# A change to a kernel

A Trainium2 kernel in raw Bass. Each change is traced through the code before it is run; then its result is given, and at the end why.

## The inputs

From the reference program:

~~~python
kernel_name = 'mk_flamingo_gated_d4_seqx_r8_2b45c0'
~~~

The reference program's inputs, by name, type and shape:

~~~text
x: float32 [32, 64, 128]
ctx_1024: float32 [32, 64, 128]
fside_BxS2_0: float32 [32, 64]
itok_BxS2_0_7: int32 [32, 64]
mask_BxS2_fk1: float32 [32, 64]
mask_BxS2_bf0: bool [32, 64]
g_xattn: float32 [4]
g_ffn: float32 [4]
L0_xattn_ptb_gamma: float32 [128]
L0_xattn_W_fused: float32 [128, 2176]
L0_xattn_W_attn_out: float32 [1024, 128]
L0_xattn_W_ff_out: float32 [512, 128]
L0_xattn_ca_gamma: float32 [128]
L0_xattn_ca_ctx_gamma: float32 [128]
L0_xattn_W_q: float32 [128, 1024]
L0_xattn_W_kv: float32 [128, 128]
L0_xattn_W_out: float32 [1024, 128]
L0_ffn_w_q: float32 [1024, 128]
L0_ffn_w_k: float32 [256, 128]
L0_ffn_w_v: float32 [256, 128]
L0_ffn_w_o: float32 [128, 1024]
L0_ffn_g1: float32 [128]
L0_ffn_g2: float32 [128]
L0_ffn_w_gate: float32 [8, 128]
L0_ffn_w1: float32 [8, 448, 128]
L0_ffn_w3: float32 [8, 448, 128]
L0_ffn_w2: float32 [8, 128, 448]
L1_xattn_Wq: float32 [128, 1024]
L1_xattn_Wkv: float32 [128, 2048]
L1_xattn_Wo: float32 [1024, 128]
L1_xattn_bo: float32 [128]
L1_ffn_W_router: float32 [8, 128]
L1_ffn_b_router: float32 [8]
L1_ffn_experts_inter: float32 [8, 128, 512]
L1_ffn_experts_out: float32 [8, 512, 128]
L2_xattn_Wq: float32 [128, 128]
L2_xattn_bq: float32 [128]
L2_xattn_Wk: float32 [128, 128]
L2_xattn_bk: float32 [128]
L2_xattn_Wv: float32 [128, 128]
L2_xattn_bv: float32 [128]
L2_xattn_Wo: float32 [128, 128]
L2_xattn_bo: float32 [128]
L2_ffn_w_r1: float32 [128, 32]
L2_ffn_b_r1: float32 [32]
L2_ffn_w_r2: float32 [32, 8]
L2_ffn_b_r2: float32 [8]
L2_ffn_w_h1: float32 [128, 32]
L2_ffn_b_h1: float32 [32]
L2_ffn_w_h2: float32 [32, 1]
L2_ffn_b_h2: float32 [1]
L2_ffn_expert_w1: float32 [8, 256, 64]
L2_ffn_expert_b1: float32 [8, 64]
L2_ffn_expert_w2: float32 [8, 64, 384]
L2_ffn_expert_b2: float32 [8, 384]
L2_ffn_w_s1: float32 [256, 64]
L2_ffn_b_s1: float32 [64]
L2_ffn_w_s2: float32 [64, 384]
L2_ffn_b_s2: float32 [384]
L2_ffn_shared_weight: float32 []
L2_ffn_w_f1: float32 [128, 256]
L2_ffn_b_f1: float32 [256]
L2_ffn_w_f2: float32 [256, 128]
L2_ffn_b_f2: float32 [128]
L2_ffn_integration_weight: float32 [128]
L2_ffn_mu: float32 [128]
L3_xattn_Wq: float32 [128, 128]
L3_xattn_Wk_b: float32 [8, 128, 128]
L3_xattn_Wv_b: float32 [8, 128, 128]
L3_xattn_Wo: float32 [128, 128]
L3_xattn_bo: float32 [128]
L3_ffn_w1: float32 [512, 128]
L3_ffn_w2: float32 [128, 512]
~~~

## The kernel

This version passes the check below. Parts that the changes do not touch are left out, as marked.

~~~python
from contextlib import ExitStack
import concourse.bass as bass
from concourse import mybir
import numpy as np
ALU = mybir.AluOpType
ACT = mybir.ActivationFunctionType
AX = mybir.AxisListType
F32 = mybir.dt.float32
BF16 = mybir.dt.bfloat16
I32 = mybir.dt.int32
U8 = mybir.dt.uint8
P = 128
D = 128
B, S = 32, 64
TILE_B = P // S
NT = B // TILE_B
H = 16
E = 8
NEG = -1.0e30
GROUP = 4
NG = NT // GROUP
GT = GROUP * P
def some(count):
    return not isinstance(count, int) or count > 0
class Own:
    def __init__(self, eng, sem):
        self.eng, self.sem, self.n = eng, sem, 0
    def one(self):
        self.n += 1
        return 1
    def restart(self):
        if self.n:
            self.eng.wait_ge(self.sem, self.n)
            self.eng.sem_clear(self.sem)
            self.n = 0
class Machine:
    pass
# ... lines 38 to 49 stand in the diff
        if own:
            own.restart()
    for n in range(-2, 2):
# ... lines 53 to 62 left out
        self.sem, self.base = sem, 0
def attention(m, a):
    ev = m.ev
# ... lines 66 to 79 left out
    mx = m.mx[:, 0:nh].rearrange("q (c p) -> q c p", p=2)
# ... lines 81 to 226 left out
    def act(s):
        own = Own(s, m.own_act)
        def keep_input(t):
            s.wait_ge(ev["x_turned"].sem, ev["x_turned"].base + t + 1)
            if a.ctx != "none":
                s.activation(m.cT[:, :], m.TPS[:, 128:256], ACT.Copy if a.c_gain is None else ACT.Identity,
                             scale=1.0 if a.c_gain is None else a.c_gain)
            s.activation(m.xT[:, :], m.TPS[:, 0:128], ACT.Copy if a.x_gain is None else ACT.Identity,
                         scale=1.0 if a.x_gain is None else a.x_gain).then_inc(ev["xT"].sem, 1)
        def step(n, u, on):
# ... lines 237 to 267 left out
            if on[1]:
# ... lines 269 to 274 left out
                s.activation(m.PROB[:, 0:nb * 128], m.PROB[:, 0:nb * 128], ACT.Exp, scale=a.scale).then_inc(ev["exped"].sem, 1)
        pipeline(s, own, step)
    def dve(v):
        own = Own(v, m.own_dve)
        def step(n, u, on):
# ... lines 280 to 284 left out
            if on[1]:
# ... lines 286 to 297 left out
                if a.mask:
                    v.tensor_tensor(Pv, PSv, a.mask(t).to_broadcast([128, nb, 2, S]), ALU.add).then_inc(own.sem, own.one())
                    v.wait_ge(own.sem, own.n)
                    v.tensor_reduce(mx, Pv, AX.X, ALU.max).then_inc(own.sem, own.one())
                    v.wait_ge(own.sem, own.n)
                    ins = v.tensor_tensor(Pv, Pv, bk(mx), ALU.subtract)
                else:
                    v.tensor_reduce(mx, PSv, AX.X, ALU.max).then_inc(own.sem, own.one())
# ... lines 306 to 308 left out
            if on[1]:
                t = n + 1
                v.wait_ge(ev["exped"].sem, ev["exped"].base + t + 1)
                v.tensor_reduce(rs, Pv, AX.X, ALU.add).then_inc(own.sem, own.one())
                v.wait_ge(own.sem, own.n)
                if a.rowscale:
                    v.reciprocal(rs, rs).then_inc(own.sem, own.one())
                    v.wait_ge(own.sem, own.n)
                    ins = v.tensor_scalar(rs, rs, a.rowscale(t), None, ALU.mult)
# ... lines 318 to 323 stand in the diff
                a.finish(v, own, n).then_inc(ev["done"].sem, 1)
        pipeline(v, own, step)
    def pool(g):
        def step(n, u, on):
            if on[1]:
                t = n + 1
                if a.pool_front:
                    a.pool_front(g, t, 1 - u)
                g.wait_ge(ev["rinv"].sem, ev["rinv"].base + t + 1)
                g.tensor_tensor(Pv, Pv, bk(rs), ALU.mult).then_inc(ev["probs"].sem, 1)
        pipeline(g, None, step)
    def sp(q):
        if a.ctx == "load":
            def step(n, u, on):
                if on[2]:
# ... lines 339 to 341 left out
                    src = m.ctx_tiles[bass.ds(t, 1), :, :].rearrange("a p d -> (a p) d")
                    q.dma_start(m.cx[:, u, :], src).then_inc(m.cx_loaded[u], 16)
# ... lines 344 to 347 left out
def narrow_attention(m, a):
    ev = m.ev
# ... lines 350 to 353 left out
    mx = m.mx[:, 0:16].rearrange("q (c p) -> q c p", p=2)
# ... lines 355 to 358 left out
    def wide(ap):
        return ap.unsqueeze(3).to_broadcast([128, 8, 2, S])
    def v_block(u, b, c):
        at = ((2 * u + b) * 8 + c) * 32
        return m.VP[:, at:at + 32]
    def spread_v(put, bank, u):
        for b in range(2):
            for h in range(2):
                at = (2 * u + b) * 256 + 8 * h
                dst = m.VP[64 * h:64 * h + 64, at:at + 256].rearrange("p (c x) -> p c x", c=8)[:, :, 0:8]
                ins = put(dst, bank[64 * b:64 * b + 64, 64 * h:64 * h + 64].rearrange("p (c x) -> p c x", c=8), h, b)
        return ins
    def pe(p):
        def step(n, u, on):
# ... lines 373 to 413 left out
            if on[0]:
# ... lines 415 to 420 left out
                for g in range(2):
                    for b in range(2):
                        for c in range(4):
                            at = g * P + 64 * b
# ... lines 425 to 468 left out
    def dve(v):
        own = Own(v, m.own_dve)
        v.memset(m.VP[:, :], 0.0).then_inc(own.sem, own.one())
        own.restart()
        def step(n, u, on):
# ... lines 474 to 478 left out
            if on[1]:
# ... lines 480 to 486 left out
                src = pr if a.mask else PSv
# ... lines 488 to 507 left out
    def pool(g):
        def step(n, u, on):
            if on[2]:
                g.wait_ge(ev["kept1"].sem, ev["kept1"].base + n + 3)
                g.tensor_tensor(m.KT8[:, :, :], m.KB[:, :].unsqueeze(1).to_broadcast([P, 8, P]),
                                m.own_dims[:, :].unsqueeze(2).to_broadcast([P, 8, P]), ALU.mult)\
                    .then_inc(ev["heads_split"].sem, 1)
            if on[1]:
                g.wait_ge(ev["rinv"].sem, ev["rinv"].base + n + 2)
                g.tensor_tensor(prob(1 - u), prob(1 - u), wide(rs), ALU.mult).then_inc(ev["probs"].sem, 1)
        pipeline(g, None, step)
    def sp(q):
        def step(n, u, on):
            if on[2]:
# ... lines 522 to 524 left out
                src = m.ctx_tiles[bass.ds(t, 1), :, :].rearrange("a p d -> (a p) d")
# ... lines 526 to 542 left out
        before=(q[:, None] < q[None, :]).astype(np.float32),
# ... lines 544 to 553 left out
def program(nc, t, out, stop=99):
    m = Machine()
    ctx = ExitStack()
    with ctx:
        def sb(name, shape, dt=F32, stack=ctx):
            return stack.enter_context(nc.sbuf_tensor(name, shape, dt))
        class Arena:
            def __init__(self, name, floats):
                self.buf, self.at, self.floats = sb(name, [P, floats]), 0, floats
            def cut(self, shape):
                n = int(np.prod(shape[1:]))
                assert self.at + n <= self.floats, (self.at, n)
                ap = self.buf[0:shape[0], self.at:self.at + n]
                self.at += n
                if len(shape) == 2:
                    return ap
                names = "abcd"[:len(shape) - 1]
                return ap.rearrange("p (%s) -> p %s" % (" ".join(names), " ".join(names)),
                                    **{k: v for k, v in zip(names, shape[1:])})
            def again(self):
                self.at = 0
        def ps(name, shape):
            return ctx.enter_context(nc.psum_tensor(name, shape, F32))
        def sem(name):
            return ctx.enter_context(nc.semaphore(name))
        X = m.X = sb("X", [P, NT * D])
        XIN = m.XIN = sb("XIN", [P, NT * D])
        table = {name: sb("table_" + name, [P, CONST[name].shape[1]]) for name in ON_CHIP}
        m.ident, m.causal, m.before, m.ones = table["ident"], table["causal"], table["before"], table["ones"]
# ... lines 583 to 598 left out
        m.mx = sb("mx", [P, H])
        m.rs = sb("rs", [P, H])
        m.TPS = ps("TPS", [P, 512])
        m.RING = ps("RING", [P, 1024])
        m.PS = ps("PS", [P, 1024])
# ... lines 604 to 609 left out
        m.ev = {n: Event(sem(n)) for n in names}
        ev = m.ev
        m.own_act, m.own_dve, m.own_pool = sem("own_act"), sem("own_dve"), sem("own_pool")
        m.cx_loaded = [sem("even_context_loaded"), sem("odd_context_loaded")]
        s_const, s_x, s_ready = sem("constants_loaded"), sem("x_loaded"), sem("setup_done")
        s_var, s_rstd = sem("variance_ready"), sem("rstd_ready")
        s_stored = sem("stored")
        m.weights = {}
        prog = dict(pe=[], act=[], dve=[], pool=[], sp=[])
# ... lines 619 to 622 left out
        def load(group, pairs):
            s = sem("loaded_" + group)
            m.weights[group] = (s, 16 * len(pairs))
            def f(q):
                for dst, src in pairs:
                    q.dma_start(dst, src, allow_slow_non_contiguous=True).then_inc(s, 16)
            prog["sp"].append(f)
        def loaded(eng, group):
            s, n = m.weights[group]
            eng.wait_ge(s, n)
        m.loaded = loaded
# ... lines 634 to 660 left out
        def statistics(src, mv, rstd, eps, rms=False):
            k = m.nvar = m.nvar + 1
            def dve(v):
                own = Own(v, m.own_dve)
                for i in range(NT):
                    v.bn_stats(m.st[:, i, :], src[:, i * D:(i + 1) * D]).then_inc(own.sem, own.one())
# ... lines 667 to 678 left out
            def pool(g):
                g.wait_ge(s_var, k)
                g.tensor_tensor(rstd[:, :], rstd[:, :], m.mhalf[:, :], ALU.pow).then_inc(s_rstd, 1)
            prog["dve"].append(dve)
            prog["pool"].append(pool)
        def norm_to_xin():
            def dve(v):
# ... lines 686 to 688 left out
                v.tensor_tensor(y3, x3, m.mv[:, :, 0:1].to_broadcast([P, NT, D]), ALU.subtract).then_inc(own.sem, own.one())
                v.wait_ge(own.sem, own.n)
                v.tensor_tensor(y3, y3, m.rstd[:, :].unsqueeze(2).to_broadcast([P, NT, D]), ALU.mult).then_inc(own.sem, own.one())
# ... lines 692 to 715 left out
            return f
        def q_keep(j):
# ... lines 718 to 724 stand in the diff
        Wq0 = RB.cut([P, 1024])
        Wkv0 = RB.cut([P, 128])
        Wo0 = RB.cut([P, 8, D])
# ... lines 728 to 730 left out
        m.VW = m.V[:, :, :, :].rearrange("p u b w -> p u (b w)")[:, :, 0:256].rearrange("p u (k d) -> p u k d", d=D)
        m.QW = m.QT[:, :, :].rearrange("p c q -> p (c q)")
# ... lines 733 to 743 stand in the diff
        load("layer0_cross", [(Wq0[:, :], t["L0_xattn_W_q"]), (Wkv0[:, :], t["L0_xattn_W_kv"]),
# ... lines 745 to 750 stand in the diff
        statistics(XIN, m.mv, m.rstd, 1e-5)
        prog["pe"].append(lambda p: loaded(p, "layer0_fused"))
        def mqa_kv(w, src, k0):
            def f(p, bank, i, u):
                for h in range(2):
                    p.matmul(bank[64 * h:64 * h + 64, 0:P], w[:, k0:k0 + 64], src[:, :], start=True, stop=True)
# ... lines 757 to 776 left out
        def finish_into_x(gate):
            def f(v, own, i):
                return v.scalar_tensor_tensor(tile_of(X, i), m.OPS[:, 0:128], m.tg[:, gate:gate + 1], tile_of(X, i),
                                              ALU.mult, ALU.add)
            return f
        def normalise(src):
            def f(v, own, i, u):
                norm_tile(v, m.xn[:, u, :], src, i, mv2, m.rstd).then_inc(ev["xn"].sem, 1)
            return f
        def normalise_both(v, own, i, u):
            norm_tile(v, m.cx[:, u, :], m.CTX, i, cmv2, m.crstd)
            norm_tile(v, m.xn[:, u, :], XIN, i, mv2, m.rstd).then_inc(ev["xn"].sem, 1)
        def causal_mask(i):
            return m.causal[:, :].unsqueeze(1).unsqueeze(1)
        run(Attention(extra=["gate_tanhed"], x_gain=m.gains[:, 0:1], mask=causal_mask, scale=64 ** -0.5,
# ... lines 792 to 795 left out
                 q_ready=["kept0", "kept1", "kept2"], v_ready=["kept2"], w_out=Wao,
                 more_out=lambda u: [(UT[:, u, c, :], Wffo[:, c, :]) for c in range(4)],
# ... lines 798 to 804 stand in the diff
            run(Attention(ctx="normed", x_gain=m.gains[:, 1:2], c_gain=m.gains[:, 2:3], scale=64 ** -0.5,
# ... lines 806 to 830 stand in the diff
            n = m.n_turned = m.n_turned + 1
            bank = m.PTP[:, (n % 2) * 512:(n % 2) * 512 + 512]
            def pe(p):
                if some(n - 2):
                    p.wait_ge(s_kept_w, n - 2)
                for k, src in enumerate(sources):
                    ins = p.transpose(bank[0:cols, k * rows:(k + 1) * rows], src, m.ident[0:rows, 0:rows])
                ins.then_inc(s_turned, 1)
            def act(s):
                s.wait_ge(s_turned, n)
                s.activation(dst[0], dst[1](bank[0:cols, 0:rows * len(sources)]), ACT.Copy).then_inc(s_kept_w, 1)
            prog["pe"].append(pe)
            prog["act"].append(act)
# ... lines 844 to 894 stand in the diff
            if stop >= 4:
                RB.again()
                Wq1 = RB.cut([P, 1024])
# ... lines 898 to 912 stand in the diff
                turn([small[:, k + i, :] for i in range(4)], (wqT[:, k * P:(k + 4) * P], lambda b: b))
# ... lines 914 to 920 stand in the diff
                s.wait_ge(s_kept_w, n_q)
                a4 = wqT[:, :].rearrange("p (h r d) -> p h r d", h=8, r=2)
                b4 = wqrT[:, :].rearrange("p (h r d) -> p h r d", h=8, r=2)
                s.activation(b4[:, :, 0, :], a4[:, :, 1, :], ACT.Copy, scale=-1.0).then_inc(s_rotated, 1)
# ... lines 925 to 951 stand in the diff
                    turn([st2[:, el, par * F0 + c * KF:par * F0 + (c + 1) * KF] for c in range(CF)],
                         (dst.rearrange("f a c q -> f c a q"),
                          lambda b: b.rearrange("f (c a q) -> f c a q", c=CF, a=2)), cols=KF)
            kept_weights()
            statistics(X, m.mv, m.rstd, 1e-5)
# ... lines 957 to 973 left out
            def kv_keep(v, bank, i, u, own):
                mx, mn, sc, ri, bs = [qp[:, k, 0:4] for k in range(5)]
                b3 = bank.rearrange("p (k d) -> p k d", d=D)
                v.tensor_reduce(mx, b3, AX.X, ALU.max).then_inc(own.sem, own.one())
                v.tensor_reduce(mn, b3, AX.X, ALU.min).then_inc(own.sem, own.one())
                v.wait_ge(own.sem, own.n)
                v.tensor_tensor(sc, mx, mn, ALU.subtract).then_inc(own.sem, own.one())
                v.wait_ge(own.sem, own.n)
                v.tensor_scalar(sc, sc, 1e-5, 1.0 / 15.0, ALU.max, ALU.mult).then_inc(own.sem, own.one())
                v.wait_ge(own.sem, own.n)
                v.reciprocal(ri, sc).then_inc(own.sem, own.one())
                v.wait_ge(own.sem, own.n)
                v.tensor_tensor(bs, mn, ri, ALU.mult).then_inc(own.sem, own.one())
# ... lines 987 to 990 left out
                v.tensor_scalar(bs, bs, MAGIC, MAGIC, ALU.add, ALU.subtract).then_inc(own.sem, own.one())
                v.wait_ge(own.sem, own.n)
                v.tensor_scalar(bs, bs, 0.0, -15.0, ALU.min, ALU.max).then_inc(own.sem, own.one())
                v.wait_ge(own.sem, own.n)
                v.tensor_scalar(mx, bs, MAGIC, None, ALU.add).then_inc(own.sem, own.one())
                v.tensor_scalar(mn, bs, MAGIC + 15.0, None, ALU.add).then_inc(own.sem, own.one())
# ... lines 997 to 1001 left out
                for k in range(4):
                    dst = m.KN[:, k * P:(k + 1) * P] if k < 2 else m.VW[:, u, k - 2, :]
# ... lines 1004 to 1029 left out
            run(Attention(heads="wide", extra=["kT", "knat", "k_turned", "q_turned_by_pos"],
# ... lines 1031 to 1037 left out
                     normalise=scaled(XIN), finish=finish_into_xin))
# ... lines 1039 to 1050 left out
        def routing(w_router, gain, norm, bias=None, hidden=None):
# ... lines 1052 to 1077 left out
            def act(s):
                for g in range(NG):
                    s.wait_ge(s_r["turned"], base + g + 1)
                    s.activation(XT[:, g * GT:(g + 1) * GT], banks[g], ACT.Copy if gain is None else ACT.Identity,
                                 scale=1.0 if gain is None else gain).then_inc(s_r["T"], 1)
# ... lines 1083 to 1103 left out
        def norm_rms(v, dst, i):
# ... lines 1105 to 1107 left out
        def softmax_and_ranks():
            k = m.n_rt = m.n_rt + 1
            lg, pr = by_tile(LG[:, :]), by_tile(PR[:, :])
            def wide(x):
                return x.unsqueeze(2).to_broadcast([P, NT, E])
            def dve(v):
                own = Own(v, m.own_dve)
                v.tensor_reduce(rt[:, 0, :], lg, AX.X, ALU.max).then_inc(own.sem, own.one())
                v.wait_ge(own.sem, own.n)
                v.tensor_tensor(lg, lg, wide(rt[:, 0, :]), ALU.subtract).then_inc(s_rt_ready, 1)
                v.wait_ge(s_rt_exped, k)
                v.tensor_reduce(rt[:, 1, :], lg, AX.X, ALU.add).then_inc(own.sem, own.one())
                v.wait_ge(own.sem, own.n)
                v.reciprocal(rt[:, 1, :], rt[:, 1, :]).then_inc(own.sem, own.one())
                v.wait_ge(own.sem, own.n)
                v.tensor_tensor(pr, lg, wide(rt[:, 1, :]), ALU.mult).then_inc(own.sem, own.one())
# ... lines 1124 to 1137 left out
                v.tensor_reduce(by_tile(RW[:, :]), above, AX.X, ALU.add).then_inc(own.sem, own.one())
# ... lines 1139 to 1149 left out
        def top2_weights(normed):
            def dve(v):
# ... lines 1152 to 1156 left out
                if normed:
                    v.tensor_reduce(rt[:, 2, :], by_tile(RW[:, :]), AX.X, ALU.add).then_inc(own.sem, own.one())
                    v.wait_ge(own.sem, own.n)
                    v.reciprocal(rt[:, 2, :], rt[:, 2, :]).then_inc(own.sem, own.one())
                    v.wait_ge(own.sem, own.n)
                    v.tensor_tensor(by_tile(RW[:, :]), by_tile(RW[:, :]),
                                             rt[:, 2, :].unsqueeze(2).to_broadcast([P, NT, E]), ALU.mult).then_inc(own.sem, own.one())
# ... lines 1164 to 1169 stand in the diff
            v.memset(rt[:, 2, :], 0.0).then_inc(ev["group_done"].sem, 1)
            v.memset(rt[:, 3, :], 0.0).then_inc(ev["group_turned"].sem, 1)
            v.wait_ge(ev["group_done"].sem, 1)
# ... lines 1173 to 1182 stand in the diff
                        j = 32 * g + 4 * e + c
                        if not (e == 0 and c < 2):
                            if w_gate is not None:
# ... lines 1186 to 1194 stand in the diff
                    if e == 0:
                        p.wait_ge(ev["group_done"].sem, base["group_done"] + g)
# ... lines 1197 to 1204 left out
                def turn(g):
                    p.wait_ge(ev["group_normed"].sem, base["group_normed"] + g + 1)
                    for i in range(GROUP):
                        ins = p.transpose(m.TPS[:, i * P:(i + 1) * P], XG[:, i, :], m.ident[:, :])
                    ins.then_inc(ev["group_turned"].sem, 1)
                def group(g, last=False):
                    p.wait_ge(ev["group_T"].sem, base["group_T"] + g + 1)
                    up(g, 0)
                    for e in range(E):
                        if e + 1 < E:
                            up(g, e + 1)
                        if e == E - 2 and not last:
                            turn(g + 1)
                        down(g, e)
                turn(0)
                with p.Fori(0, NG - 1) as g:
                    group(g)
                group(NG - 1, True)
            def act(s):
# ... lines 1224 to 1230 stand in the diff
                            j = 32 * g + 4 * e + c
# ... lines 1232 to 1238 stand in the diff
                        keep_turned(g + 1)
                keep_turned(0)
                with s.Fori(0, NG - 1) as g:
                    group(g)
                group(NG - 1, True)
            def dve(v):
                own = Own(v, m.own_dve)
                acc = m.ACC
                def add(g, e):
                    v.wait_ge(ev["down"].sem, base["down"] + 8 * g + e + 1)
                    for i in range(GROUP):
                        scalar = RW[:, bass.ds((4 * g + i) * E + e, 1)]
                        src = m.PTP[:, (e % 2) * 512 + i * P:(e % 2) * 512 + (i + 1) * P]
# ... lines 1252 to 1257 left out
                def normalise_group(g):
                    for i in range(GROUP):
                        ins = norm(v, XG[:, i, :], 4 * g + i)
                    ins.then_inc(ev["group_normed"].sem, 1)
                def group(g, last=False):
                    for e in range(E):
                        if w_gate is not None:
# ... lines 1265 to 1272 stand in the diff
                            v.wait_ge(ev["group_turned"].sem, base["group_turned"] + g + 1)
                            normalise_group(g + 1)
                    add(g, E - 1)
                    a2 = acc.rearrange("p i d -> p (i d)")
                    if residual is not None:
                        v.tensor_tensor(a2, a2, tile_of(residual, g, GT), ALU.add).then_inc(own.sem, own.one())
                        v.wait_ge(own.sem, own.n)
                    v.scalar_tensor_tensor(tile_of(X, g, GT), a2, m.tg[:, gate:gate + 1], tile_of(X, g, GT),
                                           ALU.mult, ALU.add).then_inc(ev["group_done"].sem, 1)
                    own.restart()
                    v.wait_ge(ev["group_done"].sem, base["group_done"] + g + 1)
                with v.Fori(0, NG - 1) as g:
                    group(g)
                group(NG - 1, True)
            def dve_first(v):
                for i in range(GROUP):
# ... lines 1289 to 1294 stand in the diff
                       group_done=NG, silued=32 * NG if w_gate is not None else 0)
            for n, k in per.items():
# ... lines 1297 to 1322 left out
        def narrow_buffers():
# ... lines 1324 to 1327 left out
            m.VP = WORK.cut([P, 4 * 256 + 8])
            m.PROB2 = WORK.cut([P, 2 * 1024])
            m.PT8 = WORK.cut([P, 8, P])
# ... lines 1331 to 1337 stand in the diff
            valid = WORK.cut([P, NT])
            bo1 = WORK.cut([P, D])
            br1 = WORK.cut([P, E])
            halves = "(t b) s -> b t s"
            def of_keys(name, hb, words=S):
                return t[name].rearrange(halves, b=2)[hb].unsqueeze(0).to_broadcast([64, NT, words])
# ... lines 1344 to 1349 left out
            def masks_pool(g):
# ... lines 1351 to 1356 left out
                g.tensor_scalar(cm[:, :, :], cm[:, :, :], 1.0, None, ALU.subtract).then_inc(s_masks, 1)
                g.wait_ge(s_masks, 3)
                g.tensor_scalar(near[:, :, :], cm[:, :, :], -(1e-8 + 1e-5), NEG, ALU.is_ge, ALU.mult).then_inc(s_masks, 1)
# ... lines 1360 to 1362 left out
                g.tensor_tensor(cm[:, :, :], cm[:, :, :], near[:, :, :], ALU.mult).then_inc(s_masks, 1)
            prog["pool"].append(masks_pool)
            statistics(XIN, m.mv, m.rstd, 1e-5, rms=True)
            routing(wgT[:, 0, :], m.gains[:, 4:5], norm_rms)
            softmax_and_ranks()
            top2_weights(True)
# ... lines 1369 to 1375 stand in the diff
            RA.again()
            TMPO = RA.cut([P, D])
            WoE = RA.cut([P, E, 4, D])
            NEXT_A = RA.at
            w_done = ev["group_done"].base
            load("layer1_expert_out", [(WoE[:, e, :, :], t["L1_ffn_experts_out"][e].rearrange("(c p) h -> p c h", p=P))
                                       for e in range(E)])
            def mask1(v):
                v.wait_ge(s_masks, 6)
                own = Own(v, m.own_dve)
                v.tensor_reduce(valid[:, :], cm[:, :, :], AX.X, ALU.max).then_inc(own.sem, own.one())
# ... lines 1387 to 1427 left out
            run(Attention(ctx="load", cx_base=next_ctx(), many_k=True, scale=64 ** -0.5,
# ... lines 1429 to 1434 left out
                     normalise=normalise(X), finish=finish_biased(1, bo1)))
            barrier()
        if stop >= 5:
# ... lines 1438 to 1468 left out
            def count(p):
# ... lines 1470 to 1477 left out
        if stop >= 6:
# ... lines 1479 to 1539 left out
            def spread_wo(g):
# ... lines 1541 to 1544 left out
                src = nat2[:, 3, :].rearrange("p (h c x) -> p h c x", h=2, x=8)
# ... lines 1546 to 1555 left out
            def one(w, src):
                def f(p, bank, i, u):
                    return p.matmul(bank[:, 0:P], w, src[:, :], start=True, stop=True)
                return f
# ... lines 1560 to 1572 left out
            run(Attention(heads="narrow", ctx="load", cx_base=next_ctx(), scale=float(1 / np.sqrt(np.float32(8))),
# ... lines 1574 to 1576 left out
                          w_out=wT2[:, 3:5, :], normalise=normalise(X), finish=finish_biased(2, bo2)))
            barrier()
        if stop >= 7:
# ... lines 1580 to 1622 left out
            W = GT // 2
# ... lines 1624 to 1654 left out
            def pe(p):
# ... lines 1656 to 1680 left out
                def hidden(y, g, it):
# ... lines 1682 to 1836 left out
                def wide(x):
                    return x.unsqueeze(1).to_broadcast([P, 3, W])
# ... lines 1839 to 1925 left out
            def pool(q):
                with q.Fori(0, NG) as g:
                    for x, it in slots:
                        y = st[x]
                        for c in range(4):
                            q.wait_ge(y.sem["hid_gelu"], y.nth("hid_gelu", g, 5 * it + c + 2))
                            q.tensor_tensor(y.MH[:, 1, c, :], y.HG[:, c, :], y.MK[:, 1, c, :], ALU.mult)\
                                .then_inc(y.sem["masked1"], 1)
# ... lines 1934 to 2126 left out
        src = XIN if stop in (0, 2) else X
# ... lines 2128 to 2171 left out
~~~

## The check

Each version is built for the chip and then run in the instruction-level simulator with its race detector on. The run must end, and the outputs must be finite and agree with the reference within bounds. A version can fail by a data race, a semaphore race, a deadlock, NaN or inf, wrong values, a read of memory that it has not written, or a refusal by the build. The simulator fills memory that was never written with NaN and refuses most reads of bytes that still belong to an earlier tile. The race detector takes semaphore waits and drains, with what follows from them, as order. Queue order serves between TensorE's matmuls and transposes, except in the row-tile case below; on another engine it does not order a compute instruction's write after an earlier compute instruction's read, whatever the distance. It also counts as data races, when nothing orders them, two engines on one PSUM bank and 32-partition quadrant, reads included; two matmuls from different row tiles of one tiling mode into one bank and quadrant; and two Pool instructions in which different Q7 cores both read or both write the same 16 partitions, the cores being counted from each operand's start partition. A wait on an engine's compute instruction covers its earlier compute instructions. Most reads of SBUF or PSUM bytes last written under another tensor's name are refused, padding included.

## Change 1, to the kernel above

~~~diff
--- before.py
+++ after.py
@@ -38,12 +38,12 @@
 class Attention:
     def __init__(self, pieces, scale, w_out, normalise, finish, q_ready=(), v_ready=(), heads="pair", many_k=False,
                  ctx="none", cx_base=0, extra=(), x_gain=None, c_gain=None, mask=None, rowscale=None, dve_front=None,
-                 pool_front=None, more_out=None):
+                 pool_front=None, more_out=None, dve_extra=None):
         self.pieces, self.scale, self.q_ready, self.v_ready, self.w_out = pieces, scale, q_ready, v_ready, w_out
         self.normalise, self.finish, self.heads, self.many_k = normalise, finish, heads, many_k
         self.ctx, self.cx_base, self.extra, self.x_gain, self.c_gain = ctx, cx_base, extra, x_gain, c_gain
         self.mask, self.rowscale, self.dve_front, self.pool_front = mask, rowscale, dve_front, pool_front
-        self.more_out = more_out
+        self.more_out, self.dve_extra = more_out, dve_extra
 def pipeline(eng, own, step):
     def static(n):
         step(n, n % 2, [0 <= n + k < NT for k in range(3)])
@@ -318,6 +318,8 @@
                 else:
                     ins = v.reciprocal(rs, rs)
                 ins.then_inc(ev["rinv"].sem, 1)
+            if on[1] and a.dve_extra:
+                a.dve_extra(v, own, n + 1)
             if on[0]:
                 if some(n + 1):
                     v.wait_ge(ev["out"].sem, ev["out"].base + n + 1)
@@ -718,7 +720,7 @@
             def f(s, bank, i, u, own):
                 return s.activation(m.QT[:, 4 * j:4 * j + 4, :], bank.rearrange("p (c q) -> p c q", c=4), ACT.Copy)
             return f
-        WORK, RB, RA = Arena("work_arena", 11904), Arena("arena_b", 8400), Arena("arena_a", 25000)
+        WORK, RB, RA = Arena("work_arena", 11008), Arena("arena_b", 8400), Arena("arena_a", 25700)
         Wf = RB.cut([P, 2176])
         Wao = RB.cut([P, 8, D])
         Wffo = RB.cut([P, 4, D])
@@ -733,11 +735,10 @@
         m.PROB = WORK.cut([P, 1024])
         m.PT = WORK.cut([P, 8, P])
         m.OT = WORK.cut([P, 8, P])
-        m.ON = WORK.cut([P, P])
-        m.KN = WORK.cut([P, 768])
         EG = WORK.cut([P, 512])
         UT = WORK.cut([P, 2, 4, P])
         m.CTX = WORK.cut([P, NT * D])
+        m.KN = m.CTX[:, 0:768]
         load("layer0_fused", [(Wf[:, :], t["L0_xattn_W_fused"]),
                               (Wao[:, :, :], t["L0_xattn_W_attn_out"].rearrange("(c p) d -> p c d", p=P)),
                               (Wffo[:, :, :], t["L0_xattn_W_ff_out"].rearrange("(c p) d -> p c d", p=P))])
@@ -745,6 +746,69 @@
                               (Wo0[:, :, :], t["L0_xattn_W_out"].rearrange("(c p) d -> p c d", p=P)),
                               (m.CTX[:, :].rearrange("p (t d) -> p t d", d=D),
                                t["ctx_1024"].rearrange("(t b) s d -> (b s) t d", b=TILE_B))])
+        KF, CF = 112, 4
+        F0 = KF * CF
+        NGR = E * F0 // P
+        wqT = RA.cut([P, 8 * P])
+        wqrT = RA.cut([P, 8 * P])
+        wkvT = RA.cut([P, 4 * P])
+        woT = RA.cut([P, 8, D])
+        w1T = RA.cut([P, E * F0 // 2]).bitcast(BF16)
+        w3T = RA.cut([P, E * F0 // 2]).bitcast(BF16)
+        w2T = RA.cut([P, E, CF, D])
+        AT_W1, AT_W3, AT_W2, AT_SMALL = 0, E * CF, 2 * E * CF, 2 * E * CF + NGR
+        QALL = RA.cut([P, AT_SMALL + 20, P])
+        QN = (AT_SMALL + 20) // NT
+        QS = sb("QS", [P, AT_SMALL + 20])
+        qp = sb("qp", [P, 5, 8])
+        wgT = sb("wgT", [P, 2, E])
+        wg_n = sb("wg_n", [E, 2, D])
+        MAGIC = 12582912.0
+        s_cleared, s_w0 = sem("unused_rows_cleared"), sem("loaded_layer0_ffn")
+        def clear_rows(v):
+            v.memset(QALL[96:128, AT_W1:AT_W2, :], 0.0).then_inc(s_cleared, 1)
+        prog["dve"].insert(0, clear_rows)
+        def load_blocks(q):
+            q.wait_ge(s_cleared, 1)
+            for first, name in ((AT_W1, "L0_ffn_w1"), (AT_W3, "L0_ffn_w3")):
+                q.dma_start(QALL[0:KF, first:first + E * CF, :],
+                            t[name].rearrange("e f d -> (e f) d").rearrange("(k p) d -> p k d", p=KF)).then_inc(s_w0, 16)
+            st2 = QALL[:, AT_W2:AT_W2 + NGR, :].rearrange("p (e g) q -> p e (g q)", e=4)
+            for eh in range(2):
+                for el in range(4):
+                    q.dma_start(st2[64 * eh:64 * eh + 64, el, :],
+                                t["L0_ffn_w2"][4 * eh + el].rearrange("(p r) f -> p (r f)", r=2)).then_inc(s_w0, 16)
+            small = QALL[:, AT_SMALL:AT_SMALL + 20, :]
+            for at, n, name in ((0, 8, "w_q"), (8, 2, "w_k"), (10, 2, "w_v")):
+                q.dma_start(small[:, at:at + n, :], t["L0_ffn_" + name].rearrange("(k p) d -> p k d", p=P)).then_inc(s_w0, 16)
+            q.dma_start(small[:, 12:20, :], t["L0_ffn_w_o"].rearrange("p (k d) -> p k d", k=8)).then_inc(s_w0, 16)
+        prog["sp"].append(load_blocks)
+        load("routers", [(wg_n[:, 0, :], t["L0_ffn_w_gate"]), (wg_n[:, 1, :], t["L1_ffn_W_router"])])
+        def quantise_blocks(v, own, i):
+            mx, mn, ri, bs = [qp[:, k, 0:QN] for k in range(4)]
+            blocks, sc = QALL[:, bass.ds(QN * i, QN), :], QS[:, bass.ds(QN * i, QN)]
+            def then(ins):
+                ins.then_inc(own.sem, own.one())
+                v.wait_ge(own.sem, own.n)
+            v.tensor_reduce(mx, blocks, AX.X, ALU.max).then_inc(own.sem, own.one())
+            then(v.tensor_reduce(mn, blocks, AX.X, ALU.min))
+            then(v.tensor_tensor(sc, mx, mn, ALU.subtract))
+            then(v.tensor_scalar(sc, sc, 1e-5, 1.0 / 15.0, ALU.max, ALU.mult))
+            then(v.reciprocal(ri, sc))
+            v.tensor_tensor(bs, mn, ri, ALU.mult).then_inc(own.sem, own.one())
+            for k in range(QN):
+                b = QALL[:, bass.ds(QN * i + k, 1), :].rearrange("p a q -> p (a q)")
+                v.tensor_scalar(b, b, ri[:, k:k + 1], MAGIC, ALU.mult, ALU.add).then_inc(own.sem, own.one())
+            v.wait_ge(own.sem, own.n)
+            then(v.tensor_scalar(bs, bs, MAGIC, MAGIC, ALU.add, ALU.subtract))
+            then(v.tensor_scalar(bs, bs, 0.0, -15.0, ALU.min, ALU.max))
+            v.tensor_scalar(mx, bs, MAGIC, None, ALU.add).then_inc(own.sem, own.one())
+            then(v.tensor_scalar(mn, bs, MAGIC + 15.0, None, ALU.add))
+            for k in range(QN):
+                b = QALL[:, bass.ds(QN * i + k, 1), :].rearrange("p a q -> p (a q)")
+                v.tensor_scalar(b, b, mx[:, k:k + 1], mn[:, k:k + 1], ALU.max, ALU.min).then_inc(own.sem, own.one())
+            v.wait_ge(own.sem, own.n)
+            then(v.tensor_scalar(blocks, blocks, MAGIC, None, ALU.subtract))
         prog["dve"].append(lambda v: loaded(v, "x"))
         statistics(X, m.mv, m.rstd, 1e-5)
         norm_to_xin()
@@ -798,7 +862,7 @@
                  normalise=normalise(XIN), finish=finish_into_xin))
         barrier()
         if stop >= 1:
-            prog["dve"].append(lambda v: loaded(v, "layer0_cross"))
+            prog["dve"].append(lambda v: (loaded(v, "layer0_cross"), v.wait_ge(s_w0, 16 * 14)))
             prog["pe"].append(lambda v: loaded(v, "layer0_cross"))
             statistics(m.CTX, m.cmv, m.crstd, 1e-5)
             statistics(XIN, m.mv, m.rstd, 1e-5)
@@ -806,25 +870,10 @@
                      pieces=[dict(pe=q_piece(Wq0, 0), act=q_keep(0)), dict(pe=q_piece(Wq0, 1), act=q_keep(1)),
                              dict(pe=mqa_kv(Wkv0, m.cT, 0), act=mqa_keep)],
                      q_ready=["kept0", "kept1", "kept2"], v_ready=["kept2"], w_out=Wo0,
-                     normalise=normalise_both, finish=finish_into_x(0)))
+                     normalise=normalise_both, finish=finish_into_x(0), dve_extra=quantise_blocks))
             barrier()
-        wqT = RA.cut([P, 8 * P])
-        wqrT = RA.cut([P, 8 * P])
-        wkvT = RA.cut([P, 4 * P])
-        woT = RA.cut([P, 8, D])
-        KF, CF = 112, 4
-        F0 = KF * CF
-        w1T = RA.cut([P, E * F0])
-        w3T = RA.cut([P, E * F0])
-        w2T = RA.cut([P, E, CF, D])
-        NGR = E * F0 // P
-        small = RA.cut([P, 20, P])
-        stage = [RA.cut([P, NGR, P]) for i in range(2)]
-        wgT = sb("wgT", [P, 2, E])
-        wg_n = sb("wg_n", [E, 2, D])
-        qp = sb("qp", [P, 5, NGR])
         s_turned, s_kept_w, s_quant = sem("weights_turned"), sem("weights_kept"), sem("weights_quantised")
-        s_stage, s_rotated = sem("staged_again"), sem("rotation_ready")
+        s_rotated = sem("rotation_ready")
         m.n_turned = 0
         m.n_quant = 0
         def turn(sources, dst, rows=P, cols=P):
@@ -844,51 +893,13 @@
         def kept_weights():
             n = m.n_turned
             prog["pe"].append(lambda p: p.wait_ge(s_kept_w, n))
-        MAGIC = 12582912.0
-        def quantise(v, own, w, g, prm=None):
-            rows = w.shape[0]
-            mx, mn, sc, ri, bs = [qp[0:rows, k, 0:g] for k in range(5)]
-            def wide(x):
-                return x.unsqueeze(2).to_broadcast([rows, g, P])
-            v.tensor_reduce(mx, w, AX.X, ALU.max).then_inc(own.sem, own.one())
-            v.wait_ge(own.sem, own.n)
-            v.tensor_reduce(mn, w, AX.X, ALU.min).then_inc(own.sem, own.one())
-            v.wait_ge(own.sem, own.n)
-            v.tensor_tensor(sc, mx, mn, ALU.subtract).then_inc(own.sem, own.one())
-            v.wait_ge(own.sem, own.n)
-            v.tensor_scalar(sc, sc, 1e-5, 1.0 / 15.0, ALU.max, ALU.mult).then_inc(own.sem, own.one())
-            v.wait_ge(own.sem, own.n)
-            v.reciprocal(ri, sc).then_inc(own.sem, own.one())
-            v.wait_ge(own.sem, own.n)
-            v.tensor_tensor(bs, mn, ri, ALU.mult).then_inc(own.sem, own.one())
-            v.wait_ge(own.sem, own.n)
-            v.tensor_scalar(bs, bs, -1.0, MAGIC, ALU.mult, ALU.add).then_inc(own.sem, own.one())
-            v.wait_ge(own.sem, own.n)
-            v.tensor_scalar(bs, bs, MAGIC, 0.0, ALU.subtract, ALU.max).then_inc(own.sem, own.one())
-            v.wait_ge(own.sem, own.n)
-            v.tensor_scalar(bs, bs, 15.0, None, ALU.min).then_inc(own.sem, own.one())
-            v.wait_ge(own.sem, own.n)
-            v.tensor_tensor(w, w, wide(ri), ALU.mult).then_inc(own.sem, own.one())
-            v.wait_ge(own.sem, own.n)
-            v.tensor_scalar(w, w, MAGIC, MAGIC, ALU.add, ALU.subtract).then_inc(own.sem, own.one())
-            v.wait_ge(own.sem, own.n)
-            v.tensor_tensor(w, w, wide(bs), ALU.add).then_inc(own.sem, own.one())
-            v.wait_ge(own.sem, own.n)
-            v.tensor_scalar(w, w, 0.0, 15.0, ALU.max, ALU.min).then_inc(own.sem, own.one())
-            v.wait_ge(own.sem, own.n)
-            v.tensor_tensor(w, w, wide(bs), ALU.subtract).then_inc(own.sem, own.one())
-            v.wait_ge(own.sem, own.n)
-            return v.tensor_tensor(w, w, wide(sc), ALU.mult)
-        def quantised(w, g, group, extra_wait=None):
+        def scaled_weights(first, count):
             k = m.n_quant = m.n_quant + 1
             def dve(v):
-                if group:
-                    loaded(v, group)
-                if extra_wait:
-                    v.wait_ge(*extra_wait)
-                own = Own(v, m.own_dve)
-                quantise(v, own, w, g).then_inc(s_quant, 1)
-                own.restart()
+                w = QALL[:, first:first + count, :]
+                v.tensor_tensor(w, w, QS[:, first:first + count].unsqueeze(2).to_broadcast([P, count, P]), ALU.mult)\
+                    .then_inc(s_quant, 1)
+                v.wait_ge(s_quant, k)
             prog["dve"].append(dve)
             prog["pe"].append(lambda p: p.wait_ge(s_quant, k))
         if stop >= 2:
@@ -898,15 +909,8 @@
                 Wkv1 = RB.cut([P, 2048])
                 Wo1 = RB.cut([P, 8, D])
                 WiE = RB.cut([P, E, 4 * P])
-            load("layer0_small", [(small[:, 0:8, :], t["L0_ffn_w_q"].rearrange("(k p) d -> p k d", p=P)),
-                                  (small[:, 8:10, :], t["L0_ffn_w_k"].rearrange("(k p) d -> p k d", p=P)),
-                                  (small[:, 10:12, :], t["L0_ffn_w_v"].rearrange("(k p) d -> p k d", p=P)),
-                                  (small[:, 12:20, :], t["L0_ffn_w_o"].rearrange("p (k d) -> p k d", k=8)),
-                                  (wg_n[:, 0, :], t["L0_ffn_w_gate"]), (wg_n[:, 1, :], t["L1_ffn_W_router"])])
-            rows = "e f d -> (e f) d"
-            load("layer0_w1", [(stage[0][:, :, :], t["L0_ffn_w1"].rearrange(rows).rearrange("(k p) d -> p k d", p=P))])
-            load("layer0_w3", [(stage[1][:, :, :], t["L0_ffn_w3"].rearrange(rows).rearrange("(k p) d -> p k d", p=P))])
-            quantised(small[:, :, :], 20, "layer0_small")
+            small = QALL[:, AT_SMALL:AT_SMALL + 20, :]
+            scaled_weights(AT_SMALL, 20)
             def flat(k):
                 return lambda b: b.rearrange("p (k q) -> p k q", k=k)
             for k in range(0, 8, 4):
@@ -914,7 +918,7 @@
             turn([small[:, 8 + i, :] for i in range(4)], (wkvT[:, :], lambda b: b))
             for k in range(0, 8, 4):
                 turn([small[:, 12 + k + i, :] for i in range(4)], (woT[:, k:k + 4, :], flat(4)))
-            prog["pe"].append(lambda p: loaded(p, "layer0_small"))
+            prog["pe"].append(lambda p: loaded(p, "routers"))
             turn([wg_n[:, i, :] for i in range(2)], (wgT[:, :, :], flat(2)), rows=E)
             n_q = m.n_turned
             def rotate(s):
@@ -925,27 +929,16 @@
                 s.activation(b4[:, :, 1, :], a4[:, :, 0, :], ACT.Copy).then_inc(s_rotated, 1)
             prog["act"].append(rotate)
             prog["pe"].append(lambda p: p.wait_ge(s_rotated, 2))
-            quantised(stage[0][:, :, :], NGR, "layer0_w1")
-            for k in range(0, NGR, 4):
-                turn([stage[0][:, k + i, :] for i in range(4)], (w1T[:, k * P:(k + 4) * P], lambda b: b))
-            n_w1 = m.n_turned
-            quantised(stage[1][:, :, :], NGR, "layer0_w3")
-            for k in range(0, NGR, 4):
-                turn([stage[1][:, k + i, :] for i in range(4)], (w3T[:, k * P:(k + 4) * P], lambda b: b))
+            for first, dst in ((AT_W1, w1T), (AT_W3, w3T)):
+                for e in range(E):
+                    turn([QALL[0:KF, first + CF * e + c, :] for c in range(CF)], (dst[:, e * F0:(e + 1) * F0], lambda b: b),
+                         rows=KF)
             if stop >= 4:
                 load("layer1_attention", [(Wq1[:, :], t["L1_xattn_Wq"]), (Wkv1[:, :], t["L1_xattn_Wkv"]),
                                           (Wo1[:, :, :], t["L1_xattn_Wo"].rearrange("(c p) d -> p c d", p=P))])
                 load("layer1_experts", [(WiE[:, :, :], t["L1_ffn_experts_inter"].rearrange("e h i -> h e i"))])
-            st2 = stage[0][:, :, :].rearrange("p (e g) q -> p e (g q)", e=4)
-            def load_w2(q):
-                q.wait_ge(s_turned, n_w1)
-                for eh in range(2):
-                    for el in range(4):
-                        q.dma_start(st2[64 * eh:64 * eh + 64, el, :],
-                                    t["L0_ffn_w2"][4 * eh + el].rearrange("(p r) f -> p (r f)", r=2))\
-                            .then_inc(s_stage, 16)
-            prog["sp"].append(load_w2)
-            quantised(stage[0][:, :, :], NGR, None, (s_stage, 128))
+            scaled_weights(AT_W2, NGR)
+            st2 = QALL[:, AT_W2:AT_W2 + NGR, :].rearrange("p (e g) q -> p e (g q)", e=4)
             for el in range(4):
                 for par in range(2):
                     dst = w2T[0:KF, :, :, :].rearrange("f (a e) c (q r) -> f a e c q r", a=2, r=2)[:, :, el, :, :, par]
@@ -1164,6 +1157,7 @@
                     v.wait_ge(own.sem, own.n)
                 own.restart()
             prog["dve"].append(dve)
+        s_whole, s_part = sem("group_whole"), sem("parts_ready")
         for n in ("group_normed", "group_turned", "group_T", "up", "silued", "hidden", "down", "summed", "group_done"):
             ev[n] = Event(sem(n))
         def one_ahead(v):
@@ -1173,10 +1167,11 @@
             v.wait_ge(ev["group_turned"].sem, 1)
         prog["dve"].append(one_ahead)
         ev["group_done"].base = ev["group_turned"].base = 1
-        def experts(kf, w_in, w_gate, w_out, gain, norm, gate, residual):
+        def experts(kf, w_in, w_gate, w_out, gain, norm, gate, residual, scales=None):
             base = {n: ev[n].base for n in ("group_normed", "group_turned", "group_T", "up", "silued", "hidden",
                                                      "down", "summed", "group_done", "done")}
             XG, XGT = m.XG, m.XGT
+            parts = [m.X3[:, k, :] for k in range(3)] if scales else [XGT[:, :]]
             def pe(p):
                 def up(g, e):
                     for c in range(4):
@@ -1186,9 +1181,13 @@
                                 p.wait_ge(ev["silued"].sem, base["silued"] + j - 1)
                             p.wait_ge(ev["hidden"].sem, base["hidden"] + j - 1)
                         bank = (c % 2) * 512
-                        ins = p.matmul(m.RING[0:kf, bank:bank + 512], w_in(e, c), XGT[:, :], start=True, stop=True)
+                        for k in range(len(parts)):
+                            ins = p.matmul(m.RING[0:kf, bank:bank + 512], w_in(e, c), parts[k],
+                                           start=(k == 0), stop=(k == len(parts) - 1))
                         if w_gate is not None:
-                            ins = p.matmul(m.PS[0:kf, bank:bank + 512], w_gate(e, c), XGT[:, :], start=True, stop=True)
+                            for k in range(len(parts)):
+                                ins = p.matmul(m.PS[0:kf, bank:bank + 512], w_gate(e, c), parts[k],
+                                               start=(k == 0), stop=(k == len(parts) - 1))
                         ins.then_inc(ev["up"].sem, 1)
                 def down(g, e):
                     p.wait_ge(ev["hidden"].sem, base["hidden"] + 32 * g + 4 * e + 4)
@@ -1224,7 +1223,7 @@
                 def keep_turned(g):
                     s.wait_ge(ev["group_turned"].sem, base["group_turned"] + g + 1)
                     s.activation(XGT[:, :], m.TPS[:, :], ACT.Copy if gain is None else ACT.Identity,
-                                 scale=1.0 if gain is None else gain).then_inc(ev["group_T"].sem, 1)
+                                 scale=1.0 if gain is None else gain).then_inc(s_whole if scales else ev["group_T"].sem, 1)
                 def group(g, last=False):
                     for e in range(E):
                         for c in range(4):
@@ -1232,7 +1231,8 @@
                             s.wait_ge(ev["up"].sem, base["up"] + j + 1)
                             src = m.RING[0:kf, (c % 2) * 512:(c % 2) * 512 + 512]
                             if w_gate is not None:
-                                s.activation(m.SG[0:kf, c % 2, :], src, ACT.Silu).then_inc(ev["silued"].sem, 1)
+                                s.activation(m.SG[0:kf, c % 2, :], src, ACT.Silu, scale=scales[0][0:kf, 4 * e + c:4 * e + c + 1])\
+                                    .then_inc(ev["silued"].sem, 1)
                             else:
                                 s.activation(m.UTE[0:kf, e % 2, c, :], src, ACT.Relu).then_inc(ev["hidden"].sem, 1)
                     if not last:
@@ -1265,8 +1265,10 @@
                             for c in range(4):
                                 j = 32 * g + 4 * e + c
                                 v.wait_ge(ev["silued"].sem, base["silued"] + j + 1)
-                                v.tensor_tensor(m.UTE[0:kf, e % 2, c, :], m.PS[0:kf, (c % 2) * 512:(c % 2) * 512 + 512],
-                                                m.SG[0:kf, c % 2, :], ALU.mult).then_inc(ev["hidden"].sem, 1)
+                                v.scalar_tensor_tensor(m.UTE[0:kf, e % 2, c, :],
+                                                       m.PS[0:kf, (c % 2) * 512:(c % 2) * 512 + 512],
+                                                       scales[1][0:kf, 4 * e + c:4 * e + c + 1], m.SG[0:kf, c % 2, :],
+                                                       ALU.mult, ALU.mult).then_inc(ev["hidden"].sem, 1)
                         if e:
                             add(g, e - 1)
                         if e == 2 and not last:
@@ -1289,6 +1291,24 @@
                     ins = norm(v, XG[:, i, :], i)
                 ins.then_inc(ev["group_normed"].sem, 1)
             prog["dve"].insert(m.before_ranks, dve_first)
+            def pool(q):
+                def group(g):
+                    q.wait_ge(s_whole, g + 1)
+                    q.tensor_copy(m.X3[:, 0, :], XGT[:, :]).then_inc(s_part, 1)
+                    q.wait_ge(s_part, 1)
+                    q.tensor_tensor(XGT[:, :], XGT[:, :], m.X3[:, 0, :], ALU.subtract).then_inc(s_part, 1)
+                    q.wait_ge(s_part, 2)
+                    q.tensor_copy(m.X3[:, 1, :], XGT[:, :]).then_inc(s_part, 1)
+                    q.wait_ge(s_part, 3)
+                    q.tensor_tensor(XGT[:, :], XGT[:, :], m.X3[:, 1, :], ALU.subtract).then_inc(s_part, 1)
+                    q.wait_ge(s_part, 4)
+                    q.sem_clear(s_part)
+                    q.tensor_copy(m.X3[:, 2, :], XGT[:, :]).then_inc(ev["group_T"].sem, 1)
+                    q.wait_ge(ev["group_T"].sem, base["group_T"] + g + 1)
+                for g in range(NG):
+                    group(g)
+            if scales:
+                prog["pool"].append(pool)
             for k, f in (("pe", pe), ("act", act), ("dve", dve)):
                 prog[k].append(f)
             per = dict(group_normed=NG, group_turned=NG, group_T=NG, up=32 * NG, hidden=32 * NG, down=E * NG, summed=E * NG,
@@ -1331,7 +1351,8 @@
             m.OT1 = WORK.cut([P, 2, P])
         if stop >= 3:
             again()
-            near = WORK.cut([P, NT, S])
+            m.X3 = WORK.cut([P, 3 * GT // 2]).bitcast(BF16).rearrange("p (k q) -> p k q", k=3)
+            near = QALL[:, 0:8, :].rearrange("p a (b s) -> p (a b) s", s=S)
             WORK.at = WORK.floats - 1220
             xm = WORK.cut([P, NT])
             cm = WORK.cut([P, NT, S])
@@ -1369,7 +1390,7 @@
             experts(KF, lambda e, c: w1T[:, e * F0 + c * KF:e * F0 + (c + 1) * KF],
                     lambda e, c: w3T[:, e * F0 + c * KF:e * F0 + (c + 1) * KF],
                     lambda e, c: w2T[0:KF, e, c, :], m.gains[:, 4:5],
-                    norm_rms, 4, XIN)
+                    norm_rms, 4, XIN, scales=(QS[:, AT_W1:AT_W3], QS[:, AT_W3:AT_W2]))
             group_barrier()
         if stop >= 4:
             attention_buffers()
~~~

### Trace

**Step 1. The hunks in order.**
- `Attention`: gains `dve_extra`. DVE calls it with `n + 1` when `on[1]`.
- Arenas: WORK 11904→11008 floats, RA 25000→25700. `m.ON` goes, and `m.KN` becomes `m.CTX[:, 0:768]`.
- New early block: RA cuts, `QALL`, `QS`, `qp`, semaphores `s_cleared` and `s_w0`, `load_blocks`, `quantise_blocks`.
- Cross attention: DVE waits `s_w0`, and `dve_extra=quantise_blocks`.
- Weight preparation: `quantise`, `quantised`, `load_w2`, `stage` go; `scaled_weights` and 112-row turns come.
- `experts`: three bf16 parts in `m.X3`, a Pool splitter, `s_whole`, `s_part`, `scales` in the Silu and the product.
- `X3` is cut from WORK; `near` moves to `QALL[:, 0:8, :]`.

**Step 2. Shapes and space.** F0 = 448, NGR = 28, AT_W3 = 32, AT_W2 = 64, AT_SMALL = 92, QALL 112 blocks, QN = 7. RA sums to 1024+1024+512+1024+1792+1792+4096+14336 = 25600, under 25700. WORK loses 128+768 = 896, exactly the shrinkage. SBUF changes by −896+700+112+40−140 = −184 floats, so the total falls. `qp[:, k, 0:7]` fits its 8 columns, and `kv_keep` still uses 0:4.

**Step 3. Are all QALL bytes written before they are read?** W1 and W3 DMAs write rows 0:112 of blocks 0..63. Rows 112..127 come from `v.memset(QALL[96:128, AT_W1:AT_W2, :], 0.0)`, and the overlap on rows 96..111 is ordered by `q.wait_ge(s_cleared, 1)`. W2: 64 rows × 896 floats into `p e (g q)`, 7·128 = 896, both halves, eight DMAs. Small: 8+2+2+8 = 20 blocks. The DMA count is 2+8+3+1 = 14, and DVE waits 16·14 = 224, reachable only when all have landed.

**Step 4. quantise_blocks by trips.** n = −1 gives i = 0, blocks 0..6; n = 6 gives 49..55; n = 14 gives i = 15, blocks 105..111. All 112 are covered. Within a trip, `then(min)` also covers the max reduce before it. `ri` is waited before the seven scalings. `bs` and those scalings are covered by `v.wait_ge(own.sem, own.n)` before the `bs` rounding. `mx` and `mn` are overwritten only after their readers were waited on. The clamps are waited before the last subtract, itself waited. DVE queue order is never relied on.

Are the values the same? Formerly offset z = clip(−round(mn·ri), 0, 15) and clip(round(w·ri)+z, 0, 15)−z. Now bs = −z, and the clamp to [bs, bs+15] is done above MAGIC, where 12582927 is below 2^24 and exact. The integers agree. Zero rows give sc = 1e-5/15, finite.

**Step 5. Do the scales reach the right element?** Block 4e+c holds rows (e, 112c..112c+111), and `turn(... rows=KF)` puts four 112-column transposes in 448 columns, matching `w1T[:, e*F0 + c*KF]`. Output partition f of RING is row f of block 4e+c; `scales[0][0:kf, 4*e+c]` is the same row's QS. ACT computes func(scale·in) with a pointer scale. In `scalar_tensor_tensor` only PS is in PSUM, so the one-PSUM-input rule stated in the Trainium skill's "PSUM — Partial Sum Buffer" holds. Small and W2 blocks keep the explicit multiplication in `scaled_weights`, and PE waits `s_quant` 1 and then 2. The W1/W3 turns follow the first of those waits, issued by DVE after all quantising.

**Step 6. bf16.** Weights are integers of magnitude at most 15, exact in bf16. Three residual parts recover nearly all of an fp32 mantissa. Both matmul operands are bf16 and accumulation stays fp32 in PSUM. Three matmuls go to one RING bank with start on the first and stop on the last, then three to the PS bank; no group is interleaved within a bank.

**Step 7. The Pool splitter.** Group 0: ACT's `keep_turned(0)` raises `s_whole` to 1, Pool copies, subtracts, copies, subtracts with waits 1..4, clears `s_part` after `wait_ge(s_part, 4)`, then the third copy raises group_T. Each overwrite of XGT follows a waited read. Group 1 starts from `s_part` = 0. ACT contributes 1 + (NG−1) = 4 `s_whole` increments for Pool waits 1..4.

Can Pool overwrite X3 while PE reads group g? ACT calls `keep_turned(g + 1)` only after waiting up = 32g+32, which the last `up` matmul of the group increments; Pool follows through `s_whole`. Can ACT overwrite XGT before Pool's third copy? Those up increments lie behind PE's group_T wait, which that copy raises. TPS reuse is ordered likewise through s_whole, Pool and group_T. Pool operands all start at partition 0, so the core caution in "GPSIMD Engine Reference" (no ordering between Q7 cores) is met by like-to-like partitions plus waits.

**Step 8. Removed waits.** `load_w2` held SP at `s_turned >= n_w1`, protecting stage 0. W2 now has its own blocks, so that reason is gone. Later SP loads also stood behind it: the `xm` and `cm` loads, whose waits are left out. The RB loads stood before it in SP's order, so they lose nothing. A barrier after the wide attention still stands between; whether it includes SP is not printed.

**Step 9. Aliases.** KN over CTX: the printed writer of KN is the wide attention's `kv_keep`, after the barrier ending cross attention, CTX's last printed reader. `WORK.at = WORK.floats - 1220` puts `xm` at 11008−1220 = 9788. If CTX ends at 11008, it starts at 8960 and KN ends at 9728, below `xm`; early mask loads would miss KN. X3 takes 768 floats where `near` took 1024, but the tail moves 896 lower, so room there tightens by 640 floats; the preceding cuts are not shown and no assertion compares X3 with that tail. It stays unknown.

`near` overwrites W1 blocks 0..7 after PE turned them, and the wide attention's Pool chain follows PE. `near` is written by `tensor_scalar(near, cm)` before its read. RA's later reuse to 4224 stays below QALL at 11264.

**Step 10. Weighing.** No printed line yields a fault. The riskiest new access is the Pool rewrite of X3 and XGT between groups, closed by ACT's wait on `up` before `keep_turned(g + 1)` and by `s_whole`. What remains is the tighter WORK tail and the SP wait lost, both resting on omitted lines. The forecast is a pass.

Verdict before the run: it passes the check (chance of passing: 75 in 100).

### Result

The version passed the check.

## Why change 1 passed

A near version failed with a data race:

~~~text
RaceCondition: Serialization hazard (Pool instruction with Q7 core 0 writing SBUF partitions 96-111 then Pool instruction with Q7 core 6 writing SBUF partitions 96-111): the earlier instruction is Pool instruction #5 and engine Pool is only synchronized with Pool instructions through #4 when the current instruction issues; two Q7 cores both reading, or both writing, the same 16 SBUF partitions at the same time can corrupt data and hang the Pool engine (seen on trn2 hardware). Make the Pool engine wait for the earlier instruction's completion before it issues the current one.
Earlier instruction:
[cut]
~~~

From that version to this one:

~~~diff
--- before.py
+++ after.py
@@ -766,7 +766,7 @@
         MAGIC = 12582912.0
         s_cleared, s_w0 = sem("unused_rows_cleared"), sem("loaded_layer0_ffn")
-        def clear_rows(g):
-            g.memset(QALL[96:128, AT_W1:AT_W2, :], 0.0).then_inc(s_cleared, 1)
-        prog["pool"].append(clear_rows)
+        def clear_rows(v):
+            v.memset(QALL[96:128, AT_W1:AT_W2, :], 0.0).then_inc(s_cleared, 1)
+        prog["dve"].insert(0, clear_rows)
         def load_blocks(q):
             q.wait_ge(s_cleared, 1)
~~~

The clearing of the unused rows could most easily have broken it: `QALL[96:128, AT_W1:AT_W2, :]` starts at partition 96. In the near version Pool issued that memset. Cores are counted from the operand's start partition, so core 0 wrote partitions 96-111. The message sets this against a later Pool instruction in which core 6 wrote the same partitions, as happens when an operand starts at 0. Pool was known finished only through #4, and the memset's `.then_inc(s_cleared, 1)` was waited on by SP alone, in `q.wait_ge(s_cleared, 1)`; no printed Pool line waited on it. Which later instruction is the partner is not printed; the message cuts it off.

Here `v.memset(QALL[96:128, AT_W1:AT_W2, :], 0.0).then_inc(s_cleared, 1)` runs on DVE, placed by `prog["dve"].insert(0, clear_rows)`. DVE has no Q7 cores, so the pair does not exist. SP's wait still orders the DMA over rows 96 to 111 after the memset. The rule comes from the message; the GPSIMD page supports it in saying that consecutive Pool instructions are not a barrier between cores.

The other new Pool work, `X3` and `XGT`, is printed with a wait between dependent steps.

On a chip. No chip run of this version is shown, and a pass in the simulator leaves that open.

The trace in hindsight. The forecast was right. Step 3 closed the deciding line for coverage and for the DMA overlap, but never asked which engine clears partitions 96 to 127. Step 7 mentioned start partitions only for the splitter.

Step 9 states without support "room there tightens by 640 floats": `X3` takes 768 floats where `near` took 1024, 256 fewer, while the tail starts 896 lower; `ON` and `KN`, 128 + 768 = 896, have also left, so if `again()` resumes behind them the room grows by 256. The printed lines do not fix that point.

Steps 8 and 9 rested on left-out lines: the mask loads, the barrier after the wide attention, which step 8 says "still stands between" though no printed line shows it, and the `again()` cuts. The pass settles those doubts for the simulator.

To carry over. When a change adds a Pool instruction whose operand starts above partition 0, count its Q7 cores from that start and look for a Pool wait before the next Pool instruction on those partitions; another engine's wait alone does not serve, and moving the operation to DVE removes the pair.
